# A change to a kernel

A Trainium2 kernel in Tile. Each change is traced through the code before it is run; then its result is given, and at the end why.

## The inputs

From the reference program:

~~~python
kernel_name = 'mk_adaln_d2_jaxref_r8_4f40ed'
~~~

The reference program's inputs, by name, type and shape:

~~~text
L0_attn_x: float32 [16, 512, 128]
L0_attn_w_attn: float32 [128, 384]
L0_attn_w_proj: float32 [128, 128]
L0_ffn_W_r: float32 [128, 128]
L0_ffn_W_k: float32 [128, 128]
L0_ffn_W_v: float32 [128, 128]
L0_ffn_mu_r: float32 [128]
L0_ffn_mu_k: float32 [128]
L0_c: float32 [16, 128]
L0_wmod: float32 [128, 768]
L1_attn_Wq: float32 [128, 128]
L1_attn_Wk: float32 [128, 128]
L1_attn_Wv: float32 [128, 128]
L1_attn_Wg: float32 [128, 128]
L1_attn_Wo: float32 [128, 128]
L1_attn_gn_w: float32 [128]
L1_attn_gn_b: float32 [128]
L1_ffn_Wqkv: float32 [384, 128]
L1_ffn_bqkv: float32 [384]
L1_ffn_Wo: float32 [128, 128]
L1_ffn_bo: float32 [128]
L1_ffn_g1: float32 [128]
L1_ffn_be1: float32 [128]
L1_ffn_g2: float32 [128]
L1_ffn_be2: float32 [128]
L1_ffn_Wg: float32 [8, 128]
L1_ffn_W1: float32 [8, 128, 512]
L1_ffn_b1: float32 [8, 512]
L1_ffn_W2: float32 [8, 512, 128]
L1_ffn_b2: float32 [8, 128]
L1_c: float32 [16, 128]
L1_wmod: float32 [128, 768]
~~~

## The kernel

This version passes the check below. Parts that the changes do not touch are left out, as marked.

~~~python
import math
from contextlib import ExitStack
import numpy as np
import concourse.bass as bass
import concourse.tile as tile
from concourse import mybir
from concourse._compat import with_exitstack
from concourse.masks import make_identity
F32 = mybir.dt.float32
BF16 = mybir.dt.bfloat16
U32, I32 = mybir.dt.uint32, mybir.dt.int32
AF = mybir.ActivationFunctionType
ALU = mybir.AluOpType
AX = mybir.AxisListType
P = 128
B, T, C = 16, 512, 128
NH, HD = 16, 8
MH, MD = 4, 32
# ... lines 19 to 27 stand in the diff
DEN_EPS = 1e-6
NEG = -1e30
NSLOT = B * T // P + NE - 1
REGION = B * T
R_X, R_G, R_RES, R_END = np.cumsum([0, C, C, C]).tolist()
E_W1, E_W2, E_NB1, E_OUT, E_END = np.cumsum([0, DF, DF, NFC, 1]).tolist()
NONE = 1e6
V_MUR, V_MUK, V_GNW, V_GNB, V_BQ, V_BK, V_BV, V_BO, V_G1, V_BE1, V_G2, V_BE2 = range(12)
V_B2 = 12
V_B1 = V_B2 + NE
NVEC = V_B1 + NE * NFC
A_C0, A_WMOD0, A_ATTN, A_PROJ, A_R, A_K, A_V, A_END = np.cumsum(
    [0, B, 6 * C, 3 * C, C, C, C, C]
).tolist()
B_C1, B_WMOD1, B_Q, B_K, B_V, B_G, B_O, B_QKV, B_O2, B_GATE, B_END = np.cumsum(
# ... lines 43 to 59 stand in the diff
    c[:, K_MASK : K_MASK + P] = np.where(same, f32(0.0), f32(NEG))
    inv_freq = f32(1.0) / f32(10000.0) ** (np.arange(0, HD, 2, dtype=f32) / f32(HD))
    freqs = inv_freq[r % (HD // 2)][:, None] * np.arange(T, dtype=f32)[None, :]
    gamma = 1.0 - 2.0 ** (-5.0 - (r // HD).astype(np.float64))
    decay = gamma[:, None] ** (np.arange(T, dtype=np.float64) - T // 2)[None, :]
    for a, by in enumerate((decay * HD**-0.5, 1.0 / decay)):
        c[:, K_COS + a * T : K_COS + (a + 1) * T] = np.cos(freqs) * by
        c[:, K_SIN + a * T : K_SIN + (a + 1) * T] = np.sin(freqs) * by
    c[:, K_TRI : K_TRI + P] = r[:, None] < r[None, :]
    group = np.arange(4 * NBLK)
    c[:, K_TOK : K_TOK + 4 * NBLK] = (r // GRP * T + r % GRP)[:, None] + GRP * group[None, :]
    c[:, K_ROW] = r
    c[:, K_FILL : K_FILL + T * B // P] = P * np.arange(T * B // P)
    c[:, K_REG : K_REG + NE] = REGION * np.arange(NE)
    c[:, K_EXP : K_EXP + NE] = np.arange(NE)
    return c
def overlapped(chains, width=2):
    chains, running = iter(chains), []
    while True:
        while len(running) < width and (chain := next(chains, None)) is not None:
            running.append(chain)
        if not running:
            return
        for chain in list(running):
            if next(chain, chain) is chain:
                running.remove(chain)
@with_exitstack
def tile_adaln(ctx: ExitStack, tc: tile.TileContext, x, wa, wb, vec, wex, const, out):
    nc = tc.nc
    mm = nc.tensor.matmul
    tt, ts = nc.vector.tensor_tensor, nc.vector.tensor_scalar
    stt = nc.vector.scalar_tensor_tensor
    cp = ctx.enter_context(tc.tile_pool(name="const", bufs=1))
    big = ctx.enter_context(tc.tile_pool(name="big", bufs=1))
    dp = ctx.enter_context(tc.tile_pool(name="dram", bufs=1, space=bass.MemoryType.DRAM))
    token_rows = dp.tile([B * T, R_END], F32, name="token_rows")
    wa_sb = cp.tile([P, A_END], F32, name="wa_sb")
    vec_sb = cp.tile([P, NVEC], F32, name="vec_sb")
    con = cp.tile([P, K_END], F32, name="con")
    wb_sb = cp.tile([P, B_END], F32, name="wb_sb")
    nc.scalar.dma_start(out=wa_sb, in_=wa)
# ... lines 101 to 122 stand in the diff
        return sb[:, at : at + n]
    def v(i):
        return vec_sb[:, i : i + 1]
    def groups(t):
        return t.rearrange("p (g m) -> p g m", m=P)
# ... lines 128 to 134 stand in the diff
    nc.gpsimd.memset(lneps, LN_EPS)
    eps4 = cp.tile([P, NG], F32, name="eps4")
    nc.gpsimd.memset(eps4, LN_EPS)
    power = cp.tile([P, NG], F32, name="power")
    nc.gpsimd.memset(power, -0.5)
    avg = cp.tile([P, P], F32, name="avg")
# ... lines 141 to 165 stand in the diff
    half = HD // 2
    ts(wrot_v[:, :, 0:half], wqk[:, :, half:HD], -1.0, None, ALU.mult)
    nc.vector.tensor_copy(wrot_v[:, :, half:HD], wqk[:, :, 0:half])
    t_ps = bank()
    nc.tensor.transpose(t_ps[:, 0:C], wcol(wb_sb, B_V), ident)
    wvt = cp.tile([P, C], F32, name="wvt")
    nc.vector.tensor_copy(wvt, t_ps[:, 0:C])
    cen_h = cp.tile([P, P], F32, name="cen_h")
    ts(cen_h, blk, -1.0 / HD, None, ALU.mult)
# ... lines 175 to 182 stand in the diff
    wmix = cp.tile([P, 2, 2, C], F32, name="wmix")
    for a, at in enumerate((A_R, A_K)):
        ts(wmix[:, a, 0], wcol(wa_sb, at), mu[:, a : a + 1], None, ALU.mult)
        ts(wmix[:, a, 1], wcol(wa_sb, at), omu[:, a : a + 1], None, ALU.mult)
    def modulation(sb, at_c, at_w, name):
        ct = sb[:, at_c : at_c + B]
        sg = cp.tile([P, B], F32, name=name + "_sg")
        nc.scalar.activation(sg, ct, AF.Sigmoid)
        tt(sg, sg, ct, ALU.mult)
        ps = bank()
        for i in range(6):
            mm(
                ps[:, i * B : (i + 1) * B],
                lhsT=sb[:, at_w + i * C : at_w + (i + 1) * C],
                rhs=sg,
                start=True,
                stop=True,
            )
        m = cp.tile([P, 6, B], F32, name=name)
        nc.vector.tensor_copy(m.rearrange("p i b -> p (i b)"), ps[:, : 6 * B])
        for i in (1, 4):
            ts(m[:, i, :], m[:, i, :], 1.0, None, ALU.add)
        for i in (2, 5):
            g = m[:, i, :]
            sign = cp.tile([P, B], F32, name=f"{name}_s{i}")
            ts(sign, g, 0.0, 2.0, ALU.is_ge, ALU.mult)
            ts(sign, sign, -1.0, None, ALU.add)
            size = cp.tile([P, B], F32, name=f"{name}_a{i}")
            stt(size, g, -1.0, g, ALU.mult, ALU.max)
            stt(g, size, 0.25, sign, ALU.max, ALU.mult)
        return m
    mod0 = modulation(wa_sb, A_C0, A_WMOD0, "mod0")
# ... lines 215 to 221 stand in the diff
            nc.vector.bn_stats(st[:, g, :], X[:, b, g, :])
        for g in range(NG):
            nc.vector.bn_aggr(mv[:, g, :], st[:, g, :])
        yield
        rs = wk.tile([P, NG], F32, tag="rs", name="rs")
# ... lines 227 to 236 stand in the diff
                ALU.subtract,
# ... lines 238 to 251 stand in the diff
            mm(
                groups(ps)[:, n, :],
                lhsT=gate[:, b : b + 1].to_broadcast([P, P]),
                rhs=ident,
                start=True,
                stop=True,
            )
        yield
        w = wk.tile([P, 4, C], F32, tag="gated", name="gated")
        for n, (wn, factor) in enumerate(
            (
                (wcol(wa_sb, A_PROJ), 1.0),
                (wcol(wa_sb, A_V), 0.5),
                (wcol(wb_sb, B_O), 0.5),
            )
        ):
            stt(w[:, n], wn, factor, groups(ps)[:, n, :], ALU.mult, ALU.mult)
        nc.scalar.copy(w[:, 3], groups(ps)[:, 3, :])
        yield
        return w
    def by_token(ps, src, w):
        for g in range(NG):
            mm(
                groups(ps)[:, g, :],
                lhsT=groups(src)[:, g, :],
                rhs=w,
# ... lines 278 to 467 stand in the diff
        r_ps = bank()
        for g in range(NG):
            for late in range(2):
                mm(
                    groups(r_ps)[:, g, :],
                    lhsT=hs[:, 1 - late + g * P : 1 - late + (g + 1) * P],
                    rhs=wmix[:, 0, late],
                    start=late == 0,
                    stop=late == 1,
                )
        k_ps = bank()
        for late in range(2):
            mm(
                k_ps,
                lhsT=wmix[:, 1, late],
                rhs=hs[:, 1 - late : 1 - late + T],
                start=late == 0,
                stop=late == 1,
            )
# ... lines 487 to 493 stand in the diff
        vp = bank()
        by_token(vp, ka, w[:, 1])
        yield
        stt(th, th, 1.0, vp, ALU.add, ALU.mult)
        yield
        xb = X[:, b].rearrange("p g c -> p (g c)")
        nc.gpsimd.tensor_tensor(xb, xb, th, ALU.add)
        yield
# ... lines 502 to 518 stand in the diff
        gate = work("th")
        nc.scalar.activation(gate, g_ps, AF.Tanh, scale=0.5)
# ... lines 521 to 559 stand in the diff
        yield from linear_attention(b, w)
        yield from channel_mix(b, w)
        yield from retention(b, w)
        res = work("xn")
        nc.gpsimd.tensor_tensor(
# ... lines 565 to 583 stand in the diff
    nc.gpsimd.memset(none, NONE)
    nc.sync.dma_start(out=order.rearrange("(p n) a -> p (n a)", p=P), in_=none)
    by_group = token_rows.rearrange("(s g n) k -> s n g k", s=B, n=GRP)
    ex = ep.tile([P, NE, E_END], F32, name="ex")
    nc.sync.dma_start(out=ex[:, :, 0 : E_NB1], in_=wex)
    nc.vector.tensor_scalar(
        ex[:, :, E_NB1 : E_OUT],
        vec_sb[:, V_B1 : V_B1 + NE * NFC].rearrange("p (e f) -> p e f", f=NFC),
        -1.0,
        None,
        ALU.mult,
    )
    eo = bank()
    for e in range(NE):
        for f in range(NFC):
            mm(
                eo[:, e : e + 1],
                lhsT=ex[:, e, E_W2 + f * C : E_W2 + (f + 1) * C],
                rhs=v(V_B1 + e * NFC + f),
                start=f == 0,
                stop=f == NFC - 1,
            )
    nc.vector.tensor_tensor(
        ex[:, :, E_OUT], eo[:, 0:NE], vec_sb[:, V_B2 : V_B2 + NE], ALU.add
    )
    wg = ep.tile([P, NE], F32, name="wg")
    nc.vector.tensor_scalar(wg, wcol(wb_sb, B_GATE, NE), v(V_G1), None, ALU.mult)
    wg_ps = bank()
    mm(wg_ps[:, 0:NE], lhsT=cen, rhs=wg, start=True, stop=True)
    mm(
        wg_ps[:, NE : 2 * NE],
        lhsT=v(V_BE1).to_broadcast([P, P]),
        rhs=wcol(wb_sb, B_GATE, NE),
        start=True,
        stop=True,
    )
    wgc = ep.tile([P, 2, NE], F32, name="wgc")
    nc.vector.tensor_copy(wgc.rearrange("p a e -> p (a e)"), wg_ps[:, 0 : 2 * NE])
    gg2 = ep.tile([P, B, GRP], F32, name="gg2")
    ts(
        gg2,
        mod1[:, 5, :].unsqueeze(2).to_broadcast([P, B, GRP]),
        v(V_G2),
        None,
        ALU.mult,
    )
    gg2_ps = bank()
    nc.tensor.transpose(gg2_ps[:, 0:P], gg2.rearrange("p s n -> p (s n)"), ident)
    rows = []
    for n in range(2):
        row = ep.tile([P, 4, R_RES], F32, name=f"row{n}")
        nc.vector.tensor_copy(
            row[:, :, R_G:R_RES], gg2_ps[:, 0:C].unsqueeze(1).to_broadcast([P, 4, C])
        )
        rows.append(row)
    tri = ep.tile([P, P], BF16, name="tri")
    nc.vector.tensor_copy(tri, wcol(con, K_TRI))
# ... lines 641 to 643 left out
    nc.vector.tensor_copy(cnt[:, :, 0], wcol(con, K_REG, NE))
# ... lines 645 to 647 left out
    def attention(i):
        h = H[:, i, :]
        qk_ps = banks()
        for a in range(2):
            mm(qk_ps[:, a, :], lhsT=wcol(wb_sb, B_QKV + a * C), rhs=h, start=True, stop=True)
        yield
        qk = work2("qk")
        nc.scalar.activation(qk[:, 0, :], qk_ps[:, 0, :], AF.Identity, bias=v(V_BQ))
        nc.vector.tensor_scalar(qk[:, 1, :], qk_ps[:, 1, :], v(V_BK), None, ALU.add)
        yield
        v_ps = bank()
        for g in range(4):
            mm(
                v_ps[:, g * P : (g + 1) * P],
                lhsT=h[:, g * P : (g + 1) * P],
                rhs=wcol(wb_sb, B_QKV + 2 * C),
# ... lines 664 to 667 left out
        vt = work("o")
        nc.scalar.copy(vt, v_ps)
        yield
        ot_ps = bank()
        for hp in range(2):
            s_ps = banks()
            for g in range(4):
                for a in range(2):
                    r0 = (2 * hp + a) * MD
                    mm(
                        s_ps[:, a, g * P : (g + 1) * P],
                        lhsT=qk[r0 : r0 + MD, 0, g * P : (g + 1) * P],
                        rhs=qk[r0 : r0 + MD, 1, g * P : (g + 1) * P],
# ... lines 681 to 684 left out
            sc = wk.tile([P, 8, P], F32, tag="kv", name="sc")
            nc.vector.scalar_tensor_tensor(
                sc,
                s_ps.rearrange("p a (g m) -> p (a g) m", m=P),
                1.0 / math.sqrt(MD),
                mask.unsqueeze(1).to_broadcast([P, 8, P]),
                ALU.mult,
                ALU.add,
            )
            yield
            top = wk.tile([P, 8], F32, tag="top", name="top")
            nc.vector.tensor_reduce(top, sc, AX.X, ALU.max)
            yield
            pr = wk.tile([P, 8, P], F32, tag="st", name="pr")
            nc.gpsimd.tensor_tensor(
                pr, sc, top.unsqueeze(2).to_broadcast([P, 8, P]), ALU.subtract
            )
            yield
            nc.scalar.activation(pr, pr, AF.Exp)
            yield
            tot = wk.tile([P, 8], F32, tag="tot", name="tot")
            nc.vector.tensor_reduce(tot, pr, AX.X, ALU.add)
            nc.vector.reciprocal(tot, tot)
            yield
            att = wk.tile([P, 8, P], F32, tag="qs", name="att")
            nc.gpsimd.tensor_tensor(
                att, pr, tot.unsqueeze(2).to_broadcast([P, 8, P]), ALU.mult
            )
            yield
            at_ps = p2.tile([P, 8, P], F32, tag="banks", name="at_ps")
            for n in range(8):
                nc.tensor.transpose(at_ps[:, n, :], att[:, n, :], ident)
            yield
            attT = wk.tile([P, 8, P], F32, tag="ex", name="attT")
            nc.vector.tensor_copy(attT[:, 0:4, :], at_ps[:, 0:4, :])
            nc.scalar.copy(attT[:, 4:8, :], at_ps[:, 4:8, :])
            yield
            for a in range(2):
                r0 = (2 * hp + a) * MD
                for g in range(4):
                    mm(
                        ot_ps[r0 : r0 + MD, g * P : (g + 1) * P],
                        lhsT=vt[:, g * P + r0 : g * P + r0 + MD],
# ... lines 728 to 732 left out
        o = work("y")
        nc.scalar.activation(o, ot_ps, AF.Identity, bias=v(V_BV))
        yield
        pr_ps = bank()
        mm(pr_ps, lhsT=wcol(wb_sb, B_O2), rhs=o, start=True, stop=True)
        yield
        nc.vector.scalar_tensor_tensor(h, pr_ps, v(V_BO), h, ALU.add, ALU.add)
    def small(shape, tag, dtype=F32):
        return wk.tile(shape, dtype, tag=tag, name=tag)
    def stats(pool, src, n, tag):
        st = pool.tile([P, n, 6], F32, tag=tag + "_st", name="st", bufs=3)
        mv = pool.tile([P, n, 2], F32, tag=tag + "_mv", name="mv", bufs=3)
        for g in range(n):
            nc.vector.bn_stats(st[:, g, :], src[:, g * C : (g + 1) * C])
# ... lines 747 to 749 left out
        rs = pool.tile([P, n], F32, tag=tag + "_rs", name="rs", bufs=3)
        nc.scalar.activation(rs, mv[:, :, 1], AF.Sqrt, bias=lneps)
        yield
        nc.vector.reciprocal(rs, rs)
        return mv, rs
    def route(i):
        r = H[:, i, :]
        row = rows[i % 2]
        t_ps = bank()
        for g in range(4):
            nc.tensor.transpose(t_ps[:, g * P : (g + 1) * P], r[:, g * P : (g + 1) * P], ident)
        lg = bank()
        for g in range(4):
            mm(
# ... lines 764 to 770 left out
        mv, rs = yield from stats(wk, t_ps, 4, "route")
        for g in range(4):
            nc.vector.tensor_scalar(
                row[:, g, R_X:R_G],
                t_ps[:, g * C : (g + 1) * C],
# ... lines 776 to 784 left out
        nc.vector.tensor_tensor(
            eq,
            lg[:, 0 : 4 * NE].rearrange("p (g e) -> p g e", e=NE),
            rs.unsqueeze(2).to_broadcast([P, 4, NE]),
            ALU.mult,
        )
        nc.vector.tensor_tensor(
            eq, eq, wgc[:, 1, :].unsqueeze(1).to_broadcast([P, 4, NE]), ALU.add
        )
        top = small([P, 4], "top4")
        nc.vector.tensor_reduce(top, eq, AX.X, ALU.max)
        yield
        nc.vector.tensor_tensor(
            eq, eq, top.unsqueeze(2).to_broadcast([P, 4, NE]), ALU.is_equal
        )
        nc.vector.tensor_tensor(
            eq, eq, wcol(con, K_RANK, NE).unsqueeze(1).to_broadcast([P, 4, NE]), ALU.mult
        )
        first = small([P, 4], "first")
        nc.vector.tensor_reduce(first, eq, AX.X, ALU.max)
        yield
        nc.vector.tensor_tensor(
            eq, eq, first.unsqueeze(2).to_broadcast([P, 4, NE]), ALU.is_equal
# ... lines 808 to 811 left out
        pos_ps = bank()
        hot_f = hot.rearrange("p g e -> p (g e)")
        mm(pos_ps[:, 0 : 4 * NE], lhsT=tri, rhs=hot_f, start=True, stop=True)
        mm(pos_ps[:, 4 * NE : 8 * NE], lhsT=ones, rhs=hot_f, start=True, stop=True)
# ... lines 816 to 820 left out
        nc.vector.tensor_tensor_scan(
# ... lines 822 to 826 left out
            ALU.add,
# ... lines 828 to 831 left out
        nc.vector.tensor_tensor(
# ... lines 833 to 835 left out
            ALU.add,
# ... lines 837 to 839 left out
        nc.vector.tensor_reduce(to, pos, AX.X, ALU.add)
# ... lines 841 to 843 left out
        for g in range(4):
            nc.gpsimd.indirect_dma_start(
                out=order,
                out_offset=bass.IndirectOffsetOnAxis(ap=idx[:, g : g + 1], axis=0),
                in_=con[:, K_TOK + 4 * i + g : K_TOK + 4 * i + g + 1],
                in_offset=None,
            )
    def attend_and_route(i):
        yield from attention(i)
        yield
        yield from route(i)
    overlapped(attend_and_route(i) for i in range(NBLK))
    psum.close()
    tp = ctx.enter_context(tc.tile_pool(name="tiles", bufs=1))
    sp = ctx.enter_context(tc.tile_pool(name="ps", bufs=2, space=bass.MemoryType.PSUM))
# ... lines 859 to 861 left out
    tt(count, cnt[:, :, 0], wcol(con, K_REG, NE), ALU.subtract)
    nfill = T * B // P
    fill = table([P, NE, nfill], "fill")
    tt(
        fill,
        count.unsqueeze(2).to_broadcast([P, NE, nfill]),
        wcol(con, K_FILL, nfill).unsqueeze(1).to_broadcast([P, NE, nfill]),
        ALU.is_gt,
    )
    tiles = table([P, NE], "tiles")
    nc.vector.tensor_reduce(tiles, fill, AX.X, ALU.add)
# ... lines 873 to 875 left out
    nc.vector.tensor_tensor_scan(upto, one8, tiles, 0.0, ALU.mult, ALU.add)
    start = table([P, NE], "start")
    tt(start, upto, tiles, ALU.subtract)
    slot_n = con[:, K_ROW : K_ROW + 1]
    ind = table([P, NE], "ind")
    ts(ind, start, slot_n, None, ALU.is_le)
    tmp = table([P, NE], "tmp")
    ts(tmp, upto, slot_n, None, ALU.is_gt)
    tt(ind, ind, tmp, ALU.mult)
    of_slot = table([P, 3], "of_slot")
    tt(tmp, ind, wcol(con, K_EXP, NE), ALU.mult)
    nc.vector.tensor_reduce(of_slot[:, 0:1], tmp, AX.X, ALU.add)
    base = table([P, NE], "base")
    nc.vector.scalar_tensor_tensor(
        base, wcol(con, K_REG, NE), 1.0 / P, start, ALU.mult, ALU.subtract
    )
    ts(base, base, slot_n, None, ALU.add)
    tt(tmp, ind, base, ALU.mult)
    nc.vector.tensor_reduce(of_slot[:, 1:2], tmp, AX.X, ALU.add)
    nc.vector.tensor_reduce(of_slot[:, 2:3], ind, AX.X, ALU.add)
    line = table([P, 1], "line", U32)
    nc.vector.tensor_copy(line, of_slot[:, 1:2])
    listed = table([P, P], "listed")
    nc.gpsimd.indirect_dma_start(
# ... lines 900 to 902 left out
        in_offset=bass.IndirectOffsetOnAxis(ap=line[0:NSLOT], axis=0),
    )
    unused = table([P, 1], "unused")
    ts(unused, of_slot[:, 2:3], -NONE, NONE, ALU.mult, ALU.add)
    ts(listed[0:NSLOT], listed[0:NSLOT], unused[0:NSLOT], None, ALU.max)
    list_ps = sp.tile([P, P], F32, tag="x_ps", name="list_ps")
    nc.tensor.transpose(list_ps[:, 0:NSLOT], listed[0:NSLOT], ident[0:NSLOT, 0:NSLOT])
# ... lines 910 to 912 left out
    ts(take, list_ps[:, 0:NSLOT], float(B * T - 1), None, ALU.min)
    e_ps = sp.tile([P, P], F32, tag="a_ps", name="e_ps")
    nc.tensor.transpose(e_ps[0:1, :], of_slot[:, 0:1], ident)
# ... lines 916 to 918 left out
    def expert_tile(s):
        x_in = tp.tile([P, R_END], F32, tag="x_in", name="x_in", bufs=4)
        nc.gpsimd.indirect_dma_start(
# ... lines 922 to 924 left out
            in_offset=bass.IndirectOffsetOnAxis(ap=take[:, s : s + 1], axis=0),
        )
        e = nc.scalar.value_load(expert_i[0:1, s : s + 1], min_val=0, max_val=NE - 1)
        w = tp.tile([P, E_END], F32, tag="w", name="w", bufs=3)
        nc.scalar.copy(w, ex[:, bass.ds(e, 1), :].rearrange("p a k -> p (a k)"))
        yield
        x_ps = sp.tile([P, P], F32, tag="x_ps", name="x_ps")
        nc.tensor.transpose(x_ps, x_in[:, R_X:R_G], ident)
        yield
        y = tp.tile([P, P], F32, tag="y", name="y", bufs=3)
        nc.scalar.activation(y, x_ps, AF.Identity, bias=v(V_BE1), scale=v(V_G1))
        yield
        h_ps = sp.tile([P, NFC, P], F32, tag="h_ps", name="h_ps")
        for f in range(NFC):
            mm(
# ... lines 940 to 946 left out
        hid = tp.tile([P, NFC, P], F32, tag="hid", name="hid", bufs=3)
        tt(hid, h_ps, w[:, E_NB1:E_OUT].unsqueeze(2).to_broadcast([P, NFC, P]), ALU.max)
        yield
        o_ps = sp.tile([P, P], F32, tag="o_ps", name="o_ps")
        for f in range(NFC):
            mm(
                o_ps,
                lhsT=w[:, E_W2 + f * C : E_W2 + (f + 1) * C],
# ... lines 955 to 959 left out
        acc = tp.tile([P, P], F32, tag="acc", name="acc", bufs=3)
        nc.vector.scalar_tensor_tensor(acc, o_ps, w[:, E_OUT:E_END], y, ALU.add, ALU.add)
# ... lines 962 to 980 left out
    overlapped((expert_tile(s) for s in range(NSLOT)), width=4)
def kernel(**inputs):
# ... lines 983 to 986 left out
        return np.ascontiguousarray(np.concatenate(columns, axis=1))
# ... lines 988 to 1045 left out
    args = [
        nc.dram_tensor(
# ... lines 1048 to 1051 left out
    args.append(nc.dram_tensor("out_x", (B, T, C), F32, kind="ExternalOutput").ap())
# ... lines 1053 to 1058 left out
~~~

## The check

Each version is built for the chip and then run in the instruction-level simulator with its race detector on. The run must end, and the outputs must be finite and agree with the reference within bounds. A version can fail by a data race, a semaphore race, a deadlock, NaN or inf, wrong values, a read of memory that it has not written, or a refusal by the build. The simulator fills memory that was never written with NaN and refuses most reads of bytes that still belong to an earlier tile. Tile gives a tile its slot at its first write; tiles of one tag take their slots in the order in which the code first writes them, while other ready work may be reordered; a deadlock over slots is found when the kernel is built. The race detector takes semaphore waits and drains, with what follows from them, as order. Queue order serves between TensorE's matmuls and transposes, except in the row-tile case below; on another engine it does not order a compute instruction's write after an earlier compute instruction's read, whatever the distance. It also counts as data races, when nothing orders them, two engines on one PSUM bank and 32-partition quadrant, reads included; two matmuls from different row tiles of one tiling mode into one bank and quadrant; and two Pool instructions in which different Q7 cores both read or both write the same 16 partitions, the cores being counted from each operand's start partition. A wait on an engine's compute instruction covers its earlier compute instructions. Most reads of SBUF or PSUM bytes last written under another tensor's name are refused, padding included.

## Change 1, to the kernel above

~~~diff
--- before.py
+++ after.py
@@ -19,9 +19,11 @@
 NE, DF = 8, 512
 NFC = DF // P
 NBLK = 16
-CH = 64
+CH = 32
 NCH = T // CH
 NG = T // P
+NC = P // CH
+HV = HD + 1
 RG, RH = 4, 4
 GRP = 8
 LN_EPS = 1e-5
@@ -43,17 +45,17 @@
     [0, B, 6 * C, C, C, C, C, C, 3 * C, C, NE]
 ).tolist()
 (
-    K_BLK, K_HEAD, K_CAUSAL, K_RANK, K_MASK, K_COS, K_SIN, K_TRI, K_TOK, K_ROW, K_FILL, K_REG,
+    K_BLK, K_HEAD9, K_CAUSAL, K_RANK, K_MASK, K_COS, K_SIN, K_TRI, K_TOK, K_ROW, K_FILL, K_REG,
     K_EXP, K_END,
 ) = np.cumsum(
-    [0, P, NH, CH, NE, P, 2 * T, 2 * T, P, 4 * NBLK, 1, T * B // P, NE, NE]
+    [0, P, NH * HV, CH, NE, P, 2 * T, 2 * T, P, 4 * NBLK, 1, T * B // P, NE, NE]
 ).tolist()
 def constants():
     f32 = np.float32
     c = np.zeros((P, K_END), f32)
     r = np.arange(P)
     c[:, K_BLK : K_BLK + P] = r[:, None] // HD == r[None, :] // HD
-    c[:, K_HEAD : K_HEAD + NH] = r[:, None] // HD == np.arange(NH)[None, :]
+    c[:, K_HEAD9 : K_HEAD9 + NH * HV] = r[:, None] // HD == np.arange(NH * HV)[None, :] // HV
     c[:, K_CAUSAL : K_CAUSAL + CH] = r[:, None] % CH <= np.arange(CH)[None, :]
     c[:, K_RANK : K_RANK + NE] = NE - np.arange(NE, dtype=f32)
     same = r[:, None] % GRP == r[None, :] % GRP
@@ -101,22 +103,16 @@
     nc.scalar.dma_start(out=con, in_=const)
     nc.scalar.dma_start(out=vec_sb, in_=vec)
     nc.scalar.dma_start(out=wb_sb, in_=wb)
-    H = big.tile([P, B, T], F32, name="H")
-    Hg = H.rearrange("p b t -> p (b t)").rearrange("p (g s n) -> p g s n", s=B, n=GRP)
     blocks = ExitStack()
     wk = blocks.enter_context(tc.tile_pool(name="work", bufs=2))
     rp = blocks.enter_context(tc.tile_pool(name="rec", bufs=1))
-    p2 = blocks.enter_context(tc.tile_pool(name="ps2", bufs=3, space=bass.MemoryType.PSUM))
-    p1 = blocks.enter_context(tc.tile_pool(name="ps1", bufs=2, space=bass.MemoryType.PSUM))
+    p4 = blocks.enter_context(tc.tile_pool(name="ps4", bufs=1, space=bass.MemoryType.PSUM))
+    p1 = blocks.enter_context(tc.tile_pool(name="ps1", bufs=4, space=bass.MemoryType.PSUM))
     def bank():
         return p1.tile([P, T], F32, tag="bank", name="bank")
-    def banks():
-        return p2.tile([P, 2, T], F32, tag="banks", name="banks")
     def work(tag, bufs=2):
         return wk.tile([P, T], F32, tag=tag, name=tag, bufs=bufs)
-    def work2(tag, bufs=2):
-        return wk.tile([P, 2, T], F32, tag=tag, name=tag, bufs=bufs)
-    X = rp.tile([P, B, NG, C], F32, name="X")
+    X = big.tile([P, B, NG, C], F32, name="X")
     for b in range(B):
         nc.sync.dma_start(out=X[:, b], in_=x[b].rearrange("(g p) c -> p g c", p=P))
     def wcol(sb, at, n=C):
@@ -128,7 +124,7 @@
     ident = cp.tile([P, P], F32, name="ident")
     make_identity(nc, ident)
     blk = wcol(con, K_BLK)
-    head = wcol(con, K_HEAD, NH)
+    head9 = wcol(con, K_HEAD9, NH * HV)
     causal = wcol(con, K_CAUSAL, CH)
     mask = wcol(con, K_MASK)
     lneps = cp.tile([P, 1], F32, name="lneps")
@@ -141,25 +137,35 @@
     nc.gpsimd.memset(avg, 1.0 / C)
     cen = cp.tile([P, P], F32, name="cen")
     tt(cen, ident, avg, ALU.subtract)
-    avg_head = cp.tile([P, NH], F32, name="avg_head")
-    ts(avg_head, head, 1.0 / HD, None, ALU.mult)
-    keep = rp.tile([P, T], F32, name="keep")
+    keep = rp.tile([P, RH * HV, NCH], F32, name="keep")
     nc.gpsimd.memset(keep, 1.0)
-    nc.gpsimd.memset(keep[:, 0:1], 0.0)
-    keep_ch = rp.tile([P, RH * HD, NCH], F32, name="keep_ch")
-    nc.gpsimd.memset(keep_ch, 1.0)
-    nc.gpsimd.memset(keep_ch[:, :, 0:1], 0.0)
-    q_heads, v_heads, shifted = [], [], []
+    nc.gpsimd.memset(keep[:, :, 0:1], 0.0)
+    k_heads, v_heads, v_chunks, values, shifted = [], [], [], [], []
     for n in range(2):
-        t = rp.tile([P, RH, T], F32, name=f"q_heads{n}")
+        t = rp.tile([P, NCH, RH, CH], F32, name=f"k_heads{n}")
         nc.gpsimd.memset(t, 0.0)
-        q_heads.append(t)
-        t = rp.tile([P, NG, RG, RH, RH * HD], F32, name=f"v_heads{n}")
+        k_heads.append(t)
+        t = rp.tile([P, NG, NC, RH, RG * HV], F32, name=f"v_heads{n}")
         nc.vector.memset(t, 0.0)
         v_heads.append(t)
+        t = rp.tile([P, NG, RH, RG, HV], F32, name=f"values{n}")
+        nc.gpsimd.memset(t, 1.0)
+        values.append(t)
         t = rp.tile([P, T + 1], F32, name=f"shifted{n}")
         nc.gpsimd.memset(t[:, 0:1], 0.0)
         shifted.append(t)
+    for n in range(1):
+        t = rp.tile([P, NG, NC, RH, RG * HV], F32, name=f"v_chunks{n}")
+        nc.vector.memset(t, 0.0)
+        v_chunks.append(t)
+    def heads_inside(dst, w):
+        for r in range(RG):
+            nc.vector.tensor_copy(
+                dst.rearrange("p (a r d) -> p a r d", a=RH, r=RG)[:, :, r, :],
+                w[:, r * RH * HD : (r + 1) * RH * HD].rearrange("p (a d) -> p a d", d=HD),
+            )
+    wv0 = cp.tile([P, C], F32, name="wv0")
+    heads_inside(wv0, wcol(wa_sb, A_ATTN + 2 * C))
     wrot = cp.tile([P, 2, P], F32, name="wrot")
     wqk = wcol(wb_sb, B_Q, 2 * C).rearrange("p (n d) -> p n d", d=HD)
     wrot_v = wrot.rearrange("p a (h d) -> p (a h) d", d=HD)
@@ -175,8 +181,8 @@
     tt(cen_h, cen_h, ident, ALU.add)
     wv_ps = bank()
     mm(wv_ps[:, 0:C], lhsT=wvt, rhs=cen_h, start=True, stop=True)
-    wvc = cp.tile([P, C], F32, name="wvc")
-    nc.vector.tensor_copy(wvc, wv_ps[:, 0:C])
+    wv1 = cp.tile([P, C], F32, name="wv1")
+    heads_inside(wv1, wv_ps[:, 0:C])
     mu = vec_sb[:, V_MUR : V_MUK + 1]
     omu = cp.tile([P, 2], F32, name="omu")
     ts(omu, mu, -1.0, 1.0, ALU.mult, ALU.add)
@@ -215,7 +221,7 @@
     mod1 = modulation(wb_sb, B_C1, B_WMOD1, "mod1")
     gbe2 = cp.tile([P, B], F32, name="gbe2")
     ts(gbe2, mod1[:, 5, :], v(V_BE2), None, ALU.mult)
-    def norm(b, m, i, dst, like=lambda t: t):
+    def normed(b, xn):
         st = wk.tile([P, NG, 6], F32, tag="st", name="st")
         mv = wk.tile([P, NG, 2], F32, tag="mv", name="mv")
         for g in range(NG):
@@ -227,10 +233,9 @@
         nc.gpsimd.tensor_tensor(rs, mv[:, :, 1], eps4, ALU.add)
         nc.gpsimd.tensor_tensor(rs, rs, power, ALU.pow)
         yield
-        xn = work("xn")
         for g in range(NG):
             ts(
-                groups(xn)[:, g, :],
+                xn[:, g, :],
                 X[:, b, g, :],
                 mv[:, g, 0:1],
                 rs[:, g : g + 1],
@@ -238,14 +243,19 @@
                 ALU.mult,
             )
         yield
+    def turned(xn, b, m, i, dst, like=lambda t: t):
         ps = bank()
         for g in range(NG):
-            nc.tensor.transpose(groups(ps)[:, g, :], groups(xn)[:, g, :], ident)
+            nc.tensor.transpose(groups(ps)[:, g, :], xn[:, g, :], ident)
         yield
         nc.scalar.activation(
             dst, like(ps), AF.Identity, bias=m[:, i, b : b + 1], scale=m[:, i + 1, b : b + 1]
         )
         yield
+    def norm(b, m, i, dst):
+        xn = groups(work("xn"))
+        yield from normed(b, xn)
+        yield from turned(xn, b, m, i, dst)
     def gated_weights(b):
         ps = bank()
         for n, gate in enumerate((mod0[:, 2], mod0[:, 5], mod1[:, 2], gbe2)):
@@ -278,190 +288,177 @@
                 start=True,
                 stop=True,
             )
-    def spread(ps, per_head):
-        wide = work("kt")
-        nc.gpsimd.tensor_copy(
-            wide.rearrange("p (n d) -> p n d", d=HD),
-            per_head.unsqueeze(2).to_broadcast([P, NG * NH, HD]),
-        )
-        yield
-        for g in range(NG):
-            nc.tensor.transpose(groups(ps)[:, g, :], groups(wide)[:, g, :], ident)
     def attended(b, h, q, k, wv):
-        qh, vh = q_heads[b % 2], v_heads[b % 2]
+        kh, vh, vc, vt = k_heads[b % 2], v_heads[b % 2], v_chunks[0], values[b % 2]
         for n in range(NH):
             rows = slice(n * HD, (n + 1) * HD)
-            nc.sync.dma_start(out=qh[rows, n % RH, :], in_=q[rows, :])
+            nc.sync.dma_start(
+                out=kh[rows, :, n % RH, :], in_=k[rows, :].rearrange("p (c s) -> p c s", s=CH)
+            )
+        v_ps = bank()
+        by_token(v_ps, h, wv)
+        yield
+        nc.scalar.copy(
+            vt.rearrange("p g a r d -> p (g a r) d")[:, :, 0:HD],
+            v_ps.rearrange("p (n d) -> p n d", d=HD),
+        )
+        for c in range(NC):
+            rows = slice(c * CH, (c + 1) * CH)
+            nc.sync.dma_start(
+                out=vc[rows, :, c].rearrange("p g a k -> p g (a k)"),
+                in_=vt[rows].rearrange("p g a r d -> p g (a r d)"),
+            )
+            for a in range(RH):
+                nc.sync.dma_start(
+                    out=vh[a * CH : (a + 1) * CH, :, c, a, :],
+                    in_=vt[rows, :, a].rearrange("p g r d -> p g (r d)"),
+                )
         kt_ps = bank()
         for g in range(NG):
             nc.tensor.transpose(groups(kt_ps)[:, g, :], groups(k)[:, g, :], ident)
         yield
         kt = work("kt")
         nc.scalar.copy(kt, kt_ps)
-        v_ps = bank()
-        by_token(v_ps, h, wv)
-        yield
-        own = bass.AP(
-            tensor=vh.tensor,
-            offset=vh.offset,
-            ap=[vh.ap[0], [RH * RH * HD, NG * RG], [RH * HD + HD, RH], [1, HD]],
-        )
-        nc.scalar.copy(own, v_ps.rearrange("p (n a d) -> p n a d", a=RH, d=HD))
-        yield
-        nd = banks()
-        for g in range(NG):
+        yield
+        s_ps = p4.tile([P, RG, T], F32, tag="scores", name="scores")
+        for c in range(NCH):
             for r in range(RG):
-                for c in range(2):
-                    rows = slice(c * CH, (c + 1) * CH)
+                rows = slice(r * 32, (r + 1) * 32)
+                mm(
+                    s_ps[:, r, c * CH : (c + 1) * CH],
+                    lhsT=kh[rows, c].rearrange("p a s -> p (a s)"),
+                    rhs=q[rows, c * CH : (c + 1) * CH],
+                    start=True,
+                    stop=True,
+                )
+        yield
+        sc = wk.tile([P, RG, NCH, CH], F32, tag="sc", name="sc")
+        for n in range(2):
+            tt(
+                sc[:, 2 * n : 2 * n + 2].rearrange("p r c t -> p (r c) t"),
+                s_ps[:, 2 * n : 2 * n + 2].rearrange("p r (c t) -> p (r c) t", t=CH),
+                causal.unsqueeze(1).to_broadcast([P, 2 * NCH, CH]),
+                ALU.mult,
+            )
+        yield
+        added = wk.tile([P, RH * HV, NCH], F32, tag="added", name="added", bufs=1)
+        for g0 in range(0, NG, 2):
+            d_ps = bank()
+            for g in range(2):
+                for r in range(RG):
+                    n0 = g * NC * RH * HV
                     mm(
-                        nd[r * 32 : (r + 1) * 32, c, T // 2 + g * 32 : T // 2 + (g + 1) * 32],
-                        lhsT=groups(kt)[rows, g, r * 32 : (r + 1) * 32],
-                        rhs=bass.AP(
-                            tensor=vh.tensor,
-                            offset=vh[rows, g, r].offset,
-                            ap=[vh[rows].ap[0], [RH * HD + HD, RH], [1, HD]],
-                        ),
+                        d_ps[r * 32 : (r + 1) * 32, n0 : n0 + NC * RH * HV],
+                        lhsT=groups(kt)[:, g0 + g, r * 32 : (r + 1) * 32],
+                        rhs=vc[:, g0 + g]
+                        .rearrange("p c a k -> p (c a) k")[:, :, r * HV : (r + 1) * HV],
                         start=True,
                         stop=True,
                     )
-        yield
-        added = wk.tile([P, RH * HD, NCH], F32, tag="added", name="added")
-        nc.scalar.copy(
-            added.rearrange("p j (g c) -> p c g j", c=2),
-            nd[:, :, T // 2 : T // 2 + NG * 32].rearrange("p c (g j) -> p c g j", j=32),
-        )
-        yield
-        inc = wk.tile([P, RH * HD, NCH], F32, tag="inc", name="inc")
+            yield
+            nc.scalar.copy(
+                added.rearrange("p j c -> p c j")[:, g0 * NC : (g0 + 2) * NC, :],
+                d_ps[:, 0 : 2 * NC * RH * HV].rearrange("p (c j) -> p c j", j=RH * HV),
+            )
+        yield
+        inc = wk.tile([P, RH * HV, NCH], F32, tag="inc", name="inc", bufs=1)
         nc.vector.tensor_tensor_scan(
             inc.rearrange("p j n -> p (j n)"),
-            keep_ch.rearrange("p j n -> p (j n)"),
+            keep.rearrange("p j n -> p (j n)"),
             added.rearrange("p j n -> p (j n)"),
             0.0,
             ALU.mult,
             ALU.add,
         )
         yield
-        state = wk.tile([P, NCH - 1, RG, RH * HD], F32, tag="state", name="state")
+        state = wk.tile([P, NCH - 1, RG, RH * HV], F32, tag="state", name="state", bufs=1)
         nc.gpsimd.tensor_tensor(
             state,
             inc[:, :, 0 : NCH - 1]
             .rearrange("p j n -> p n j")
             .unsqueeze(2)
-            .to_broadcast([P, NCH - 1, RG, RH * HD]),
-            blk.rearrange("p (r j) -> p r j", r=RG)
+            .to_broadcast([P, NCH - 1, RG, RH * HV]),
+            head9.rearrange("p (r j) -> p r j", r=RG)
             .unsqueeze(1)
-            .to_broadcast([P, NCH - 1, RG, RH * HD]),
+            .to_broadcast([P, NCH - 1, RG, RH * HV]),
             ALU.mult,
         )
         yield
+        halves = []
         for g0 in range(0, NG, 2):
-            for r0 in range(0, RG, 2):
-                s_ps = banks()
-                for g in range(2):
-                    for r in range(2):
-                        for c in range(2):
-                            t0 = (g0 + g) * P + c * CH
-                            rows = slice((r0 + r) * 32, (r0 + r + 1) * 32)
-                            mm(
-                                s_ps[
-                                    c * CH : (c + 1) * CH, r, g * RH * CH : (g + 1) * RH * CH
-                                ].rearrange("p (a t) -> p a t", a=RH),
-                                lhsT=k[rows, t0 : t0 + CH],
-                                rhs=qh[rows, :, t0 : t0 + CH],
-                                start=True,
-                                stop=True,
-                            )
-                yield
-                sc = wk.tile([P, 2, 2, RH, CH], F32, tag="sc", name="sc", bufs=3)
-                tt(
-                    sc.rearrange("p r g a t -> p (r g a) t"),
-                    s_ps.rearrange("p r (n t) -> p (r n) t", t=CH),
-                    causal.unsqueeze(1).to_broadcast([P, 4 * RH, CH]),
-                    ALU.mult,
-                )
-                yield
-                for g in range(2):
-                    for r in range(2):
-                        for c in range(2):
-                            n = 2 * (g0 + g) + c
-                            cols = slice((r0 + r) * 32, (r0 + r + 1) * 32)
-                            rows = slice(c * CH, (c + 1) * CH)
-                            acc = nd[cols, c, (g0 + g) * CH : (g0 + g + 1) * CH]
-                            if n:
-                                mm(
-                                    acc,
-                                    lhsT=state[:, n - 1, r0 + r],
-                                    rhs=q[:, n * CH : (n + 1) * CH],
-                                    start=True,
-                                    stop=False,
-                                )
-                            for a in range(RH):
-                                mm(
-                                    acc,
-                                    lhsT=vh[rows, g0 + g, r0 + r, a],
-                                    rhs=sc[rows, r, g, a],
-                                    start=n == 0 and a == 0,
-                                    stop=a == RH - 1,
-                                )
-                yield
-        return nd
-    def in_order(t):
-        return t.rearrange("p (g c t) -> p g c t", g=NG, c=2)
-    def chunks(nd):
-        return nd[:, :, 0 : T // 2].rearrange("p c (g t) -> p g c t", g=NG)
+            o_ps = bank()
+            for g in range(2):
+                for c in range(NC):
+                    n = NC * (g0 + g) + c
+                    if n:
+                        mm(
+                            o_ps[c * CH : (c + 1) * CH, g * NH * HV : (g + 1) * NH * HV],
+                            lhsT=q[:, n * CH : (n + 1) * CH],
+                            rhs=state[:, n - 1].rearrange("p r j -> p (r j)"),
+                            start=True,
+                            stop=False,
+                        )
+                for r in range(RG):
+                    for c in range(NC):
+                        n = NC * (g0 + g) + c
+                        n0 = g * NH * HV + r * RH * HV
+                        mm(
+                            o_ps[c * CH : (c + 1) * CH, n0 : n0 + RH * HV],
+                            lhsT=sc[:, r, n],
+                            rhs=vh[:, g0 + g, c, :, r * HV : (r + 1) * HV],
+                            start=n == 0,
+                            stop=True,
+                        )
+            halves.append(o_ps[:, 0 : 2 * NH * HV].rearrange("p (n k) -> p n k", k=HV))
+            yield
+        return halves
+    def closed(b, y, w, finish):
+        y_ps = bank()
+        for g in range(NG):
+            nc.tensor.transpose(groups(y_ps)[:, g, :], groups(y)[:, g, :], ident)
+        yield
+        yt = work("kt")
+        yield from finish(yt, y_ps)
+        yield
+        pr = bank()
+        by_token(pr, yt, w)
+        yield
+        xb = X[:, b].rearrange("p g c -> p (g c)")
+        tt(xb, xb, pr, ALU.add)
+        yield
     def linear_attention(b, w):
         h = work("h")
         yield from norm(b, mod0, 0, h)
-        qk_ps = banks()
+        qk_ps = [bank(), bank()]
         for a in range(2):
-            mm(qk_ps[:, a], lhsT=wcol(wa_sb, A_ATTN + a * C), rhs=h, start=True, stop=True)
-        yield
-        ex = work2("ex")
-        nc.scalar.activation(ex, qk_ps, AF.Relu, scale=-1.0)
-        yield
-        nc.scalar.activation(ex, ex, AF.Exp, scale=-1.0)
-        yield
-        qk = work2("qk")
-        stt(
-            qk.rearrange("p a t -> p (a t)"),
-            qk_ps.rearrange("p a t -> p (a t)"),
-            0.0,
-            ex.rearrange("p a t -> p (a t)"),
-            ALU.max,
-            ALU.add,
-        )
-        q, k = qk[:, 0, :], qk[:, 1, :]
-        yield
-        zs = work("zs")
-        nc.vector.tensor_tensor_scan(zs, keep, k, 0.0, ALU.mult, ALU.add)
-        nc.gpsimd.tensor_tensor(zs, zs, q, ALU.mult)
-        nd = yield from attended(b, h, q, k, wcol(wa_sb, A_ATTN + 2 * C))
-        num = work("num")
-        nc.scalar.copy(in_order(num), chunks(nd))
-        den = bank()
-        for g in range(NG):
-            mm(
-                den[:, g * NH : (g + 1) * NH],
-                lhsT=groups(zs)[:, g, :],
-                rhs=head,
-                start=True,
-                stop=True,
-            )
-        yield
-        rd = wk.tile([P, NG * NH], F32, tag="rd", name="rd")
-        ts(rd, den[:, 0 : NG * NH], DEN_EPS, None, ALU.add)
-        nc.vector.reciprocal(rd, rd)
-        yield
-        rd_ps = bank()
-        yield from spread(rd_ps, rd)
-        yield
-        tt(num, num, rd_ps, ALU.mult)
-        yield
-        pr = bank()
-        by_token(pr, num, w[:, 0])
-        yield
-        tt(X[:, b].rearrange("p g c -> p (g c)"), X[:, b].rearrange("p g c -> p (g c)"), pr, ALU.add)
-        yield
+            mm(qk_ps[a], lhsT=wcol(wa_sb, A_ATTN + a * C), rhs=h, start=True, stop=True)
+        yield
+        qk = []
+        for a in range(2):
+            ex = work("ex")
+            nc.scalar.activation(ex, qk_ps[a], AF.Relu, scale=-1.0)
+            nc.scalar.activation(ex, ex, AF.Exp, scale=-1.0)
+            t = work("qk"[a])
+            stt(t, qk_ps[a], 0.0, ex, ALU.max, ALU.add)
+            qk.append(t)
+        yield
+        halves = yield from attended(b, h, *qk, wv0)
+        y = work("y")
+        for n, o in enumerate(halves):
+            rd = wk.tile([P, 2 * NH], F32, tag="rd", name="rd")
+            ts(rd, o[:, :, HD], DEN_EPS, None, ALU.add)
+            nc.vector.reciprocal(rd, rd)
+            tt(
+                y[:, n * 2 * C : (n + 1) * 2 * C].rearrange("p (n d) -> p n d", d=HD),
+                o[:, :, 0:HD],
+                rd.unsqueeze(2).to_broadcast([P, 2 * NH, HD]),
+                ALU.mult,
+            )
+        yield
+        def finish(yt, y_ps):
+            nc.scalar.copy(yt, y_ps)
+            yield
+        yield from closed(b, y, w[:, 0], finish)
     def channel_mix(b, w):
         hs = shifted[b % 2]
         yield from norm(b, mod0, 3, hs[:, 1 : T + 1])
@@ -487,7 +484,7 @@
         yield
         th = work("th")
         nc.scalar.activation(th, r_ps, AF.Tanh, scale=0.5)
-        ka = work("zs")
+        ka = work("kt")
         nc.scalar.activation(ka, k_ps, AF.Relu)
         nc.scalar.activation(ka, ka, AF.Square)
         yield
@@ -502,17 +499,19 @@
     def retention(b, w):
         h = work("h")
         yield from norm(b, mod1, 0, h)
-        qk_ps, rot_ps = banks(), banks()
+        qk = []
         for a in range(2):
-            mm(qk_ps[:, a], lhsT=wcol(wb_sb, B_Q + a * C), rhs=h, start=True, stop=True)
-        for a in range(2):
-            mm(rot_ps[:, a], lhsT=wrot[:, a, :], rhs=h, start=True, stop=True)
-        yield
-        qk, rot = work2("qk"), work2("ex")
-        tt(qk, qk_ps, wcol(con, K_COS, 2 * T).rearrange("p (a t) -> p a t", a=2), ALU.mult)
-        tt(rot, rot_ps, wcol(con, K_SIN, 2 * T).rearrange("p (a t) -> p a t", a=2), ALU.mult)
-        yield
-        nc.gpsimd.tensor_tensor(qk, qk, rot, ALU.add)
+            ps = bank()
+            mm(ps, lhsT=wcol(wb_sb, B_Q + a * C), rhs=h, start=True, stop=True)
+            rot_ps = bank()
+            mm(rot_ps, lhsT=wrot[:, a, :], rhs=h, start=True, stop=True)
+            yield
+            t, rot = work("qk"[a]), work("ex")
+            tt(t, ps, wcol(con, K_COS + a * T, T), ALU.mult)
+            tt(rot, rot_ps, wcol(con, K_SIN + a * T, T), ALU.mult)
+            yield
+            nc.gpsimd.tensor_tensor(t, t, rot, ALU.add)
+            qk.append(t)
         g_ps = bank()
         mm(g_ps, lhsT=wcol(wb_sb, B_G), rhs=h, start=True, stop=True)
         yield
@@ -521,39 +520,23 @@
         yield
         stt(gate, gate, 1.0, g_ps, ALU.add, ALU.mult)
         yield
-        nd = yield from attended(b, h, qk[:, 0, :], qk[:, 1, :], wvc)
-        sq = work("zs")
-        nc.scalar.activation(in_order(sq), chunks(nd), AF.Square)
-        num = work("num")
-        nc.scalar.activation(in_order(num), chunks(nd), AF.Copy, scale=v(V_GNW))
-        yield
-        var = bank()
-        for g in range(NG):
-            mm(
-                var[:, g * NH : (g + 1) * NH],
-                lhsT=groups(sq)[:, g, :],
-                rhs=avg_head,
-                start=True,
-                stop=True,
-            )
-        yield
-        rd = wk.tile([P, NG * NH], F32, tag="rd", name="rd")
-        nc.scalar.activation(rd, var[:, 0 : NG * NH], AF.Sqrt, bias=lneps)
-        yield
-        nc.vector.reciprocal(rd, rd)
-        yield
-        rs_ps = bank()
-        yield from spread(rs_ps, rd)
-        yield
-        tt(num, num, rs_ps, ALU.mult)
-        stt(num, num, v(V_GNB), gate, ALU.add, ALU.mult)
-        yield
-        pr = bank()
-        by_token(pr, num, w[:, 2])
-        yield
-        xb = X[:, b].rearrange("p g c -> p (g c)")
-        tt(xb, xb, pr, ALU.add)
-        yield
+        halves = yield from attended(b, h, *qk, wv1)
+        y = work("y")
+        for n, o in enumerate(halves):
+            yv = y[:, n * 2 * C : (n + 1) * 2 * C].rearrange("p (n d) -> p n d", d=HD)
+            nc.scalar.activation(yv, o[:, :, 0:HD], AF.Square)
+            rd = wk.tile([P, 2 * NH], F32, tag="rd", name="rd")
+            nc.vector.tensor_reduce(rd, yv, AX.X, ALU.add)
+            nc.scalar.activation(rd, rd, AF.Sqrt, bias=lneps, scale=1.0 / HD)
+            nc.vector.reciprocal(rd, rd)
+            tt(yv, o[:, :, 0:HD], rd.unsqueeze(2).to_broadcast([P, 2 * NH, HD]), ALU.mult)
+        yield
+        def finish(yt, y_ps):
+            nc.scalar.activation(yt, y_ps, AF.Identity, bias=v(V_GNB), scale=v(V_GNW))
+            yield
+            tt(yt, yt, gate, ALU.mult)
+            yield
+        yield from closed(b, y, w[:, 2], finish)
     by_time = token_rows.rearrange("(s g p) k -> s p g k", s=B, p=P)
     def both_layers(b):
         w = yield from gated_weights(b)
@@ -565,19 +548,32 @@
             groups(res), X[:, b], w[:, 3].unsqueeze(1).to_broadcast([P, NG, C]), ALU.add
         )
         nc.sync.dma_start(out=by_time[b, :, :, R_RES:R_END], in_=groups(res))
-        yield from norm(
+        yield
+        yield from normed(b, X[:, b])
+    overlapped(both_layers(b) for b in range(B))
+    blocks.close()
+    late = ctx.enter_context(tc.tile_pool(name="late", bufs=1))
+    H = late.tile([P, B, T], F32, name="H")
+    Hg = H.rearrange("p b t -> p (b t)").rearrange("p (g s n) -> p g s n", s=B, n=GRP)
+    psum = ExitStack()
+    wk = psum.enter_context(tc.tile_pool(name="work2", bufs=2))
+    p2 = psum.enter_context(tc.tile_pool(name="ps2b", bufs=2, space=bass.MemoryType.PSUM))
+    p1 = psum.enter_context(tc.tile_pool(name="ps1b", bufs=4, space=bass.MemoryType.PSUM))
+    def banks():
+        return p2.tile([P, 2, T], F32, tag="banks", name="banks")
+    def work2(tag, bufs=2):
+        return wk.tile([P, 2, T], F32, tag=tag, name=tag, bufs=bufs)
+    overlapped(
+        turned(
+            X[:, b],
             b,
             mod1,
             3,
             Hg[:, :, b, :],
             like=lambda t: t.rearrange("p (g n) -> p g n", n=GRP),
         )
-    overlapped(both_layers(b) for b in range(B))
-    blocks.close()
-    psum = ExitStack()
-    wk = psum.enter_context(tc.tile_pool(name="work2", bufs=2))
-    p2 = psum.enter_context(tc.tile_pool(name="ps2b", bufs=2, space=bass.MemoryType.PSUM))
-    p1 = psum.enter_context(tc.tile_pool(name="ps1b", bufs=4, space=bass.MemoryType.PSUM))
+        for b in range(B)
+    )
     ep = ctx.enter_context(tc.tile_pool(name="experts", bufs=1, side="right"))
     order = dp.tile([NE * REGION, 1], F32, name="order")
     none = ep.tile([P, NE * REGION // P], F32, name="none")
~~~

### Trace

1. The hunks, in order.
- Sizes: `CH = 32`, so `NCH` = 16; new `NC` = 4, `HV` = 9.
- Constants: `K_HEAD9` is 144 wide, causal is 32 wide.
- Pools: `p4` has one four-bank slot, `p1` four one-bank slots. `X` moves to `big`; `H` leaves.
- Setup: `head9`, `keep` [P,36,16], `k_heads`, `v_heads` and `values` twice each, `v_chunks` once. `wv0` and `wv1` are reordered by `heads_inside`.
- `norm` is split into `normed` and `turned`.
- `attended` is rewritten: DMA layouts, `s_ps`, `sc`, `d_ps`, `added`/`inc`/`state` with `bufs=1`, `o_ps`, `halves`. `closed` is new.
- `linear_attention`, `channel_mix` and `retention` use one-bank tiles.
- After `blocks.close()`: `late` holds `H`, then `turned` runs over all b.

2. PSUM space. `scores` is 4*512*4 = 8192 B, four banks. `bank` with 4 buffers is four banks. The total is 8 of 8. Later `ps2b` takes 2*2 and `ps1b` 4, again 8. It fits.

3. SBUF space while `work` is open, visible tiles only. `con` is 2761*4 = 11044, `wa_sb` 6720, `wb_sb` 7776, the other constants about 8.5 KB. `X` is 32768. `rec` is 2304 + 16384 + 18432 + 4608 + about 4160 + 9216 = 55104. `work` is eight 2 KiB tags twice (32768), `gated` 4096, `sc` 16384, `added` + `inc` + `state` = 2304 + 2304 + 8640 = 13248, and small tiles. The sum is near 189 KB, against about 208 KiB usable. No refusal shows.

4. Is the scores product legal and right? `lhsT=kh[rows, c]` has 32 rows and 128 columns (a, s). For r = 0, c = 0 it writes bank 0, columns 0..31; for r = 3, c = 15 it writes bank 3, columns 480..511. Row tile r only ever writes bank r, so two row tiles never meet in one bank. Head n is DMAed to slot `n % RH`, and the rest is zero from the memset, so output partition (a, s) holds head 4r+a. `r[:, None] % CH` gives s ≤ t. This closes.

5. Are the value layouts consistent? `heads_inside` puts head 4r+a at (a, r). `vt` is filled with 1.0 and elements 0..7 are overwritten, leaving the ones column. `vh[a*CH.., :, c, a, :]` is block diagonal in a. `rhs=vh[..., r*HV:(r+1)*HV]` yields 4*9 = 36 columns, and the output starts at g*144 + r*36. `head9` column (r, a, d) belongs to head 4r+a. These agree.

6. Written bits in `o_ps`. For n = 0 there is no state product, and each r matmul has start=True on disjoint columns of quadrant 0: 0, 36, 72, 108. Clearing bits leaves data alone, as the Trainium skill's PSUM page states, and none of these four accumulates. For n = 5 (g = 1, c = 1) the state matmul with start=True sets columns 144..287 in quadrant 1, and the four r matmuls then add. The g = 0 columns are complete by then. For n = 15 the state index is 14, the last of 15. All have K = 128, so no row tiles differ. Closed, as far as the written bits go.

7. `d_ps`: 2*144 = 288 columns, quadrant r, 128 rows. `added` column c is g0*4 + g*4 + c. The scan resets at `keep[:, :, 0:1]` = 0. Closed for one chain alone.

8. Two chains. `overlapped` fills `running` with two generators before the first `next`, then advances each once per round. No yield count printed in `attended` depends on b, so b = 0 and b = 1 move in lockstep. Is the single `v_chunks[0]` safe? Both chains use it. Chain 0 issues `out=vc[rows, :, c]` in one round, and chain 1 issues the same writes later in that same round. Chain 0's first `rhs=vc[:, g0 + g]` stands four yields later. Tile orders these accesses by code order, so no race arises, but chain 0 forms its state from sequence 1's values. The ones column hides nothing: the other eight columns are wrong for every chunk n > 0. This is a value fault on any schedule, if the kernel builds.

9. Do the `bufs=1` tags let both chains proceed? First `added`. Chain 1's first copy needs chain 0's `added` released, hence chain 0's second copy and scan. Chain 0's second `d_ps` needs only that chain 1's first `d_ps` be first written, and that matmul does not read `added`. Four banks suffice for the four `d_ps`. Closed. `inc`: chain 1's scan waits for chain 0's Pool multiply, which needs chain 0's `inc` and a free `state` slot. Closed.

10. `state`. The slot of chain 0 is released after its last reader, the g0 = 2 matmul reading `state[:, 14]`. Chain 1's `nc.gpsimd.tensor_tensor(state, ...)` waits for that release. The `bank` tiles are first written in code order: chain 0 o(g0=0), chain 1 o(g0=0), chain 0 o(g0=2), chain 1 o(g0=2), because one `yield` follows each `o_ps`. The first write of chain 1's o(g0=0) is g = 0, c = 1, n = 1: `rhs=state[:, n - 1]`, that is, chain 1's state. So:
- chain 1's state waits for chain 0's g0 = 2 matmuls;
- those write a `bank` tile that may be first written only after chain 1's o(g0=0);
- chain 1's o(g0=0) is first written by a matmul that reads chain 1's state.
The cycle is closed. Free banks do not help, since the tag's order is what blocks.

11. Could another write open chain 1's o(g0=0)? The n = 0 matmuls (c = 0, quadrant 0) read only `sc` and `vh`, but in code they come after the c = 1, 2, 3 state matmuls into the same bank. If same-bank TensorE instructions keep queue order, they cannot take the slot first.

12. The remaining places. `halves` keeps two banks per chain, four in all, until the `rd` multiplies read them; `y_ps` comes after those. In `retention`, `ps` and `rot_ps` of two chains take four banks and are freed by the two multiplies. `H` is written by `turned` for every b before `attention`. `gate` keeps a `th` slot per chain, two in all, which suffices. `normed(b, X[:, b])` is in place, while the DMA reads `res`, already formed. These close.

13. Weighing. Two faults are found. The slot cycle among `state` (one buffer) and `bank` (code-order first writes) is met when the kernel is built, before any value exists. The shared `v_chunks[0]` would give wrong values if the build got through. The forecast is a deadlock found at build, with wrong values as the alternative.

Verdict before the run: it deadlocks (chance of passing: 3 in 100).

### Result

The version deadlocked.

~~~text
DeadlockException: Deadlock detected!
Tile state_600 (needed by I-601, InstTensorTensor from kernel.py::375) is waiting for a slot of tag 'state' (without tag= or offset=, a tile's tag is its name) of pool 'work' (bufs=1); all of that tag's slots are held by state_598.
If the tiles on a line above must be live at the same time, raise bufs= for their tag or give some of them another tag.
  line 1049, in kernel: with tile.TileContext(nc) as tc:
~~~

## Why change 1 failed

Another version passed the same check. Against the failing version (the hunks that bear on the fault; 14 others are left out):

~~~diff
--- before.py
+++ after.py
@@ -108,8 +108,8 @@
     rp = blocks.enter_context(tc.tile_pool(name="rec", bufs=1))
     p4 = blocks.enter_context(tc.tile_pool(name="ps4", bufs=1, space=bass.MemoryType.PSUM))
     p1 = blocks.enter_context(tc.tile_pool(name="ps1", bufs=4, space=bass.MemoryType.PSUM))
-    def bank():
-        return p1.tile([P, T], F32, tag="bank", name="bank")
+    def bank(b=0):
+        return p1.tile([P, T], F32, tag=f"bank{b % 2}", name="bank", bufs=2)
     def work(tag, bufs=2):
         return wk.tile([P, T], F32, tag=tag, name=tag, bufs=bufs)
     X = big.tile([P, B, NG, C], F32, name="X")
@@ -154,7 +154,7 @@
         t = rp.tile([P, T + 1], F32, name=f"shifted{n}")
         nc.gpsimd.memset(t[:, 0:1], 0.0)
         shifted.append(t)
-    for n in range(1):
+    for n in range(2):
         t = rp.tile([P, NG, NC, RH, RG * HV], F32, name=f"v_chunks{n}")
         nc.vector.memset(t, 0.0)
         v_chunks.append(t)
@@ -289,13 +289,13 @@
                 stop=True,
             )
     def attended(b, h, q, k, wv):
-        kh, vh, vc, vt = k_heads[b % 2], v_heads[b % 2], v_chunks[0], values[b % 2]
+        kh, vh, vc, vt = k_heads[b % 2], v_heads[b % 2], v_chunks[b % 2], values[b % 2]
         for n in range(NH):
             rows = slice(n * HD, (n + 1) * HD)
             nc.sync.dma_start(
                 out=kh[rows, :, n % RH, :], in_=k[rows, :].rearrange("p (c s) -> p c s", s=CH)
             )
-        v_ps = bank()
+        v_ps = bank(b)
         by_token(v_ps, h, wv)
         yield
         nc.scalar.copy(
@@ -371,7 +370,7 @@
             ALU.add,
         )
         yield
-        state = wk.tile([P, NCH - 1, RG, RH * HV], F32, tag="state", name="state", bufs=1)
+        state = wk.tile([P, NCH - 1, RG, RH * HV], F32, tag="state", name="state")
         nc.gpsimd.tensor_tensor(
             state,
             inc[:, :, 0 : NCH - 1]
@@ -386,7 +385,7 @@
         yield
         halves = []
         for g0 in range(0, NG, 2):
-            o_ps = bank()
+            o_ps = bank(b)
             for g in range(2):
                 for c in range(NC):
                     n = NC * (g0 + g) + c
~~~

The message says `state_600`, needed by I-601, an InstTensorTensor, waits for tag `state` of pool `work` (bufs=1), held by `state_598`. The multiply is likely sequence 1's `nc.gpsimd.tensor_tensor(state, ...)`, and the holder sequence 0's tile.

The rest follows from the code. `overlapped` advances both chains one yield at a time, and one `yield` follows each `o_ps = bank()`. First writes under tag `bank` therefore come in the order chain 0 g0=0, chain 1 g0=0, chain 0 g0=2, chain 1 g0=2. `state_598` is free only after chain 0's g0=2 matmuls, the last reading `state[:, 14]`. They write a bank tile queued behind chain 1's g0=0 tile. That tile's first write, at n=1, has `rhs=state[:, n - 1]` of `state_600`. The ring closes.

The deciding rule, given with the check, is that tiles of one tag are first written in code order.

The repair drops `bufs=1` from `state`, giving two slots, and makes the tag `f"bank{b % 2}"`, so neither chain's banks queue behind the other's. Each cuts one edge of this ring, which is a cure; neither alone was run. In the kernel before the change, `state` already had the pool's two buffers, and `nd = banks()` was first written before `state` was.

On a chip. The build stops while the instructions are being ordered, so no program exists and nothing reaches a chip.

The trace in hindsight. Step 10 decided it, naming the one-slot `state`, the code order of `bank` and the matmul that ties them. Step 11 left open whether the n = 0 matmuls could take chain 1's bank first; the reported deadlock fits that they did not, though the message names no bank. Step 9's closing of `added` and `inc` fits too, since the message names only `state`. Step 3 summed visible tiles only. Step 8's second fault, `v_chunks[0]` shared by both chains, was not run; the passing version has it no longer, with `for n in range(2):` and `v_chunks[b % 2]`.

To carry over. When a tile inside two interleaved generators drops to one buffer, find its last reader and check whether that reader's output tile queues, in a tag shared by both chains, behind a tile whose first write needs the other chain's copy.
